# A change to a kernel

A Trainium2 kernel in raw Bass. Each change is traced through the code before it is run; then its result is given, and at the end why.

## The inputs

From the reference program:

~~~python
kernel_name = 'mk_gps_d2_gnn_r8_55d169'
~~~

The reference program's inputs, by name, type and shape:

~~~text
x: float32 [1250, 512]
src: int32 [40000]
dst: int32 [40000]
L0_gnn_W_init: float32 [512, 512]
L0_gnn_W_fwd: float32 [3, 512, 512]
L0_gnn_W_bwd: float32 [3, 512, 512]
L0_gnn_W_self: float32 [3, 512, 1536]
L0_mix_norm_w: float32 [1, 1, 512]
L0_mix_w_qkv: float32 [512, 1536]
L0_mix_mem_kv: float32 [2, 8, 64, 8]
L0_mix_w_out: float32 [512, 512]
L0_mix_b_out: float32 [512]
L0_mix_out_norm_w: float32 [1, 1, 512]
L0_ffn_wg: float32 [512, 8]
L0_ffn_bg: float32 [8]
L0_ffn_w1: float32 [8, 512, 1024]
L0_ffn_w3: float32 [8, 512, 1024]
L0_ffn_w2: float32 [8, 1024, 512]
L1_gnn_Wq: float32 [512, 512]
L1_gnn_bq: float32 [512]
L1_gnn_Wk: float32 [512, 512]
L1_gnn_bk: float32 [512]
L1_gnn_Wv: float32 [512, 512]
L1_gnn_bv: float32 [512]
L1_gnn_Wo: float32 [512, 512]
L1_gnn_bo: float32 [512]
L1_gnn_g0: float32 [512]
L1_gnn_b0: float32 [512]
L1_gnn_g1: float32 [512]
L1_gnn_b1: float32 [512]
L1_gnn_W1: float32 [512, 256]
L1_gnn_bf1: float32 [256]
L1_gnn_W2: float32 [256, 512]
L1_gnn_bf2: float32 [512]
L1_gnn_gn: float32 [512]
L1_gnn_bn: float32 [512]
L1_mix_qkv_w: float32 [512, 1536]
L1_mix_qkv_b: float32 [1536]
L1_mix_ln_g: float32 [512]
L1_mix_ln_b: float32 [512]
L1_mix_out_w: float32 [512, 512]
L1_mix_out_b: float32 [512]
L1_ffn_gate_w: float32 [8, 512]
L1_ffn_w1: float32 [8, 256, 512]
L1_ffn_w2: float32 [8, 512, 256]
L1_ffn_w3: float32 [8, 256, 512]
L1_ffn_sw1: float32 [256, 512]
L1_ffn_sw2: float32 [512, 256]
~~~

## The kernel

This version passes the check below. Parts that the changes do not touch are left out, as marked.

~~~python
import math
from contextlib import ExitStack
import concourse.bass as bass
from concourse import mybir
F32 = mybir.dt.float32
F32R = mybir.dt.float32r
BF16 = mybir.dt.bfloat16
F16 = mybir.dt.float16
I32 = mybir.dt.int32
ALU = mybir.AluOpType
ACT = mybir.ActivationFunctionType
AX = mybir.AxisListType.X
N = 1250
R = 125
T = N // R
D = 512
K = D // 128
# ... lines 18 to 21 left out
NP = 16 * WINDOW
CH = [(0, 418), (418, 416), (834, 416)]
class Stage:
# ... lines 25 to 32 left out
    def sb(self, name, shape, dt=F32):
        return self.ctx.enter_context(self.nc.sbuf_tensor(f"{self.name}_{name}", shape, dt))
    def ps(self, name, shape, dt=F32):
        return self.ctx.enter_context(self.nc.psum_tensor(f"{self.name}_{name}", shape, dt))
    def sem(self, name):
        sem = self.ctx.enter_context(self.nc.semaphore(f"{self.name}_{name}"))
        self.sems.append(sem)
        return sem
    def kept_sem(self, name):
        return self.nc.alloc_semaphore(f"{self.name}_{name}")
    def clear(self):
        for sem in self.sems:
            self.nc.sync.sem_clear(sem)
# ... lines 46 to 49 left out
    def __init__(self, eng, sem, base=0):
        self.eng, self.sem, self.base, self.n = eng, sem, base, 0
# ... lines 52 to 61 left out
    c["ident"] = ctx.enter_context(nc.sbuf_tensor("ident", [128, 128], F32))
# ... lines 63 to 65 left out
        filled, made = s.sem("filled"), s.sem("made")
# ... lines 67 to 78 left out
def stage_adjacency(nc, c, src_t, dst_t, dst_rows, A, AT):
    W = WINDOW
# ... lines 81 to 83 left out
    OB, AB = 3, 3
# ... lines 85 to 113 left out
        zeroed = s.sem("zeroed")
# ... lines 115 to 121 left out
        unit_done = s.sem("unit_done")
# ... lines 123 to 147 left out
            dve.tensor_scalar(diag[:], c["ident"][0:G, 0:G], gmin[:, 0:1], float(NP - W), ALU.mult, ALU.min)\
# ... lines 149 to 274 left out
def products3(pe, out, w, x, first, last):
    (wh, wl), (xh, xl) = w, x
    pe.matmul(out, wh, xh, start=first, stop=False)
    pe.matmul(out, wh, xl, start=False, stop=False)
    return pe.matmul(out, wl, xh, start=False, stop=last)
def rows(t, n=R):
    return slice(t * n, (t + 1) * n)
def row_moments(dve, link, x, stats, mv, arrival=lambda t: None):
# ... lines 283 to 289 left out
def inverse_root(dve, link, y, v, r, factor=1.0):
# ... lines 291 to 310 left out
        tp = s.ps("tp", [128, 2, K, 128])
        hp = s.ps("hp", [128, 4, 512])
# ... lines 313 to 319 left out
        turned = s.sem("turned")
        fm_hi = s.sem("fm_hi")
        fm_ready = s.sem("fm_ready")
        wi_hi = s.sem("wi_hi")
        wi_ready = s.sem("wi_ready")
        h_done = s.sem("h_done")
        h_hi = s.sem("h_hi")
# ... lines 327 to 331 left out
        units = [(ch, m) for ch in range(len(CH)) for m in range(K)]
# ... lines 333 to 404 left out
            def turn(t):
                pe.wait_ge(xn_ready, t + 1)
                if t >= 2:
                    pe.wait_ge(fm_ready, t - 1)
                for k in range(K):
                    p = pe.transpose(tp[:, t % 2, k, 0:R], xs[:, t, k * 128:(k + 1) * 128], c["ident"][0:R, 0:R])
                p.then_inc(turned, 1)
# ... lines 412 to 508 left out
        wo = s.sb("wo", [128, 2, K, D], F32R)
# ... lines 510 to 559 left out
        o_done = s.sem("o_done")
# ... lines 561 to 603 left out
                d = dve.tensor_scalar(diag[:, j, :], c["ident"][:], kmx[:, j:j + 1], None, ALU.mult)
# ... lines 605 to 778 left out
            def turn(t):
                pe.wait_ge(q_ready, t + 1)
                if t >= 2:
                    pe.wait_ge(q_lo, t - 1)
                for j in range(K):
                    p = pe.transpose(qt[:, t % 2, j, 0:R], q[:, t, rows(j, 128)], c["ident"][0:R, 0:R])
                p.then_inc(q_turned, 1)
# ... lines 786 to 798 left out
LAYERS = 3
KC = 3 * K
def stage_fuse(nc, c, w_fwd, w_bwd, w_self_t, wc_dram):
    with Stage(nc, "fuse") as s:
# ... lines 803 to 806 left out
        wo = s.sb("wo", [128, 2, 2, D], F32R)
        acc = s.ps("acc", [128, 4, D])
        raw_in = [[s.sem(f"raw_in{b}{i}") for i in range(3)] for b in range(2)]
# ... lines 810 to 819 left out
        U = 2 * K
# ... lines 821 to 825 left out
            def load(l):
                b = l % 2
                w_self = view(w_self_t[l])
                for i, w in enumerate((w_fwd, w_bwd)):
                    sp.dma_start(wx_raw[:, b, i], view(w[l])).then_inc(raw_in[b][i], 16)
                    sp.dma_start(ws_raw[:, b, part_of(i)], w_self[:, part_of(i)]).then_inc(raw_in[b][i], 16)
                sp.dma_start(ws_raw[:, b, own], w_self[:, own]).then_inc(raw_in[b][2], 16)
# ... lines 833 to 888 left out
        def _(dve):
            for what, l, i in all_steps():
# ... lines 891 to 901 left out
                else:
                    for u in range(i * K, (i + 1) * K):
                        dve.wait_ge(hi_o, l * U + u + 1)
# ... lines 905 to 907 left out
        def _(pe):
            for l in range(LAYERS):
                for u in range(U):
# ... lines 911 to 916 left out
                    for k in range(K):
                        p = products3(pe, acc[:, u % 4, :],
                                      (wx[:, 0, i, k, rows(m, 128)], wx[:, 1, i, k, rows(m, 128)]),
# ... lines 920 to 926 stand in the diff
        hT = s.sb("hT", [128, 2, K, N], F32R)
        z = s.sb("z", [R, 2, T, D], F32R)
        u = s.sb("u", [R, T, D])
# ... lines 930 to 935 stand in the diff
        h_in = [s.sem(f"h_in{j}") for j in range(T // 2)]
        wc_in = [s.sem(f"wc_in{b}") for b in range(2)]
# ... lines 938 to 946 left out
        turned = s.sem("turned")
        h_hi = s.sem("h_hi")
# ... lines 949 to 976 left out
        def _(sp):
# ... lines 978 to 984 left out
            def inputs(j):
                for part in range(2):
# ... lines 987 to 1005 stand in the diff
            def weigh(l, i, t):
# ... lines 1007 to 1032 left out
            def turn(l, t):
                n = turn_no(l, t)
                pe.wait_ge(summed, sum_no(l, 1, t) + 1)
                if n >= 2:
                    pe.wait_ge(h_lo, n - 1)
                for k in range(K):
                    p = pe.transpose(tp[:, n % 2, k, 0:R], u[:, t, rows(k, 128)], c["ident"][0:R, 0:R])
                p.then_inc(turned, 1)
# ... lines 1041 to 1048 left out
        def _(act):
            def lift(g):
# ... lines 1051 to 1053 left out
                act.activation(ab[:, g % AB], (AT, A)[d][:, :, rows(t)], ACT.Copy).then_inc(a_up, 1)
            def weighed(l, i, t):
                w = weigh_no(l, i, t)
                act.wait_ge(w_done, w + 1)
                if i == OWN:
                    if l:
                        act.wait_ge(turned, turn_no(l - 1, t) + 1)
                    act.activation(u[:, t, :], wp[:, w % WB, :], ACT.Copy).then_inc(own_out, 1)
                else:
                    act.activation(z[:, 0, t, :], wp[:, w % WB, :], ACT.Copy).then_inc(z_hi, 1)
            def high(l, t):
                n = turn_no(l, t)
                act.wait_ge(turned, n + 1)
                act.activation(hT[:, 0, :, rows(t)], tp[:, n % 2, :, 0:R], ACT.Relu).then_inc(h_hi, 1)
# ... lines 1068 to 1076 left out
            for t in range(T):
                act.wait_ge(summed, sum_no(LAYERS - 1, 1, t) + 1)
# ... lines 1079 to 1084 stand in the diff
            dve.tensor_scalar(rdeg[:], rdeg[:], 1.0, None, ALU.max).then_inc(deg, 1)
            dve.wait_ge(deg, 3)
            dve.reciprocal(rdeg[:], rdeg[:]).then_inc(deg, 1)
            dve.wait_ge(deg, 4)
            for what, l, i, t in steps():
# ... lines 1090 to 1103 left out
                elif what == "turn":
                    n = turn_no(l, t)
                    dve.wait_ge(h_hi, n + 1)
                    dve.scalar_tensor_tensor(out=hT[:, 1, :, rows(t)], in0=tp[:, n % 2, :, 0:R], scalar=0.0,
# ... lines 1108 to 1119 stand in the diff
    NT = len(terms)
    DEEP = 5
    with Stage(nc, name) as s:
# ... lines 1123 to 1130 left out
        rstd, var, root = (s.sb(n, [R, T]) for n in ("rstd", "var", "root"))
        iota_i = s.sb("iota_i", [R, T, E], I32)
# ... lines 1133 to 1139 stand in the diff
        lgs = s.sb("lgs", [R, T, E])
        lmx = s.sb("lmx", [R, T])
        t1 = s.sb("t1", [R, T, E])
        oh = s.sb("oh", [R, top, T, E])
        sel = s.sb("sel", [R, T, E])
        slots = s.sb("slots", [R, T, E])
        carry = s.sb("carry", [R, T + 1, E])
        mx, sm, id1 = (s.sb(n, [R, T]) for n in ("mx", "sm", "id1"))
        slot_f = s.sb("slot_f", [R, top, T])
# ... lines 1149 to 1154 stand in the diff
        row_e, row_b, left = (s.sb(n, [1, NP]) for n in ("row_e", "row_b", "left"))
        tp = s.ps("tp", [128, 2, K, 128])
        lg = s.ps("lg", [R, T, E])
# ... lines 1158 to 1165 left out
        turned = s.sem("turned")
        fm_hi = s.sem("fm_hi")
        fm_ready = s.sem("fm_ready")
# ... lines 1169 to 1176 left out
        zeroed = s.kept_sem("zeroed")
# ... lines 1178 to 1246 left out
        def _(dve):
# ... lines 1248 to 1321 left out
            dve.sem_inc(sel_ready, 1)
# ... lines 1323 to 1343 left out
            dve.sem_inc(slots_ready, 1)
            link(dve.tensor_tensor(cmp_[:], ends[0:1, :].unsqueeze(1).to_broadcast([1, NP, E]),
# ... lines 1346 to 1351 stand in the diff
            link(dve.tensor_tensor(cmp_[:], cmp_[:], ends[0:1, :].unsqueeze(1).to_broadcast([1, NP, E]), ALU.mult))
            link(dve.tensor_reduce(left[:], cmp_[:], AX, ALU.add))
            link(dve.scalar_tensor_tensor(out=left[:], in0=num[:], scalar=-float(CHUNK), in1=left[:],
                                          op0=ALU.mult, op1=ALU.add))
            link(dve.tensor_scalar(left[:], left[:], CHUNK / 2, 1.0, ALU.is_gt, ALU.add))
            link(dve.tensor_tensor(row_b[:], row_b[:], left[:], ALU.mult))
# ... lines 1358 to 1406 stand in the diff
                for o in range(UNROLL):
                    i = j * UNROLL + o
                    used = eng.value_load(table[0:1, 1, bass.ds(i, 1)], min_val=0, max_val=2)
                    with eng.If(used > 1):
# ... lines 1411 to 1592 stand in the diff
        yt = s.sb("yt", [R, top, T, D])
        xs = s.sb("xs", [R, T, D])
        ex = s.sb("ex", [R, T, D]) if extra is not None else None
        x_in = s.sem("x_in")
        y_in = [s.kept_sem(f"y_in{t}") for t in range(T)]
# ... lines 1598 to 1603 left out
        def _(pool):
            for t in range(T):
                for i in range(top):
                    pool.indirect_dma_start(out=yt[:, i, t, :], out_offset=None, in_=y_dram,
                                            in_offset=bass.IndirectOffsetOnAxis(ap=slot_i[:, i, t:t + 1], axis=0))\
                        .then_inc(y_in[t], 16)
            for t in range(T):
                pool.wait_ge(y_in[t], 16 * top)
# ... lines 1612 to 1645 left out
        tp = s.ps("tp", [128, 2, K, 128])
# ... lines 1647 to 1653 left out
        turned = s.sem("turned")
        scaled = s.sem("scaled")
        fm_hi = s.sem("fm_hi")
        fm_ready = s.sem("fm_ready")
        block = s.block()
        affine = gain is not None
        last = xs if norms % 2 == 0 else xn
# ... lines 1661 to 1737 left out
        tp = s.ps("tp", [128, 4, K, 128])
# ... lines 1739 to 1745 left out
        turned = s.sem("turned")
# ... lines 1747 to 1749 left out
        last = xs if norms % 2 == 0 else xn
# ... lines 1751 to 1810 left out
def stage_heads(nc, c, fm, wq, wk, wv, bq, bk, bv, q_, k_, v_, at_dram, AT):
    with Stage(nc, "heads") as s:
# ... lines 1813 to 1821 left out
        NCH = len(CH)
        per = K * NCH
        units = [(i, m, ch) for m in range(K) for ch in range(NCH) for i in range(2)] + [(2, t, 0) for t in range(T)]
        U = len(units)
# ... lines 1826 to 1891 left out
def stage_attend(nc, c, q_, k_, v_, AT, att):
    PAIRS = 4
# ... lines 1894 to 1911 left out
        units = [(hp, ch, st) for hp in range(PAIRS) for ch in range(len(CH)) for st in range(T)]
        NU = len(units)
# ... lines 1914 to 1987 left out
def stage_att_out(nc, c, att, xn_dram, wo, bo, g1, b1, w1, bf1, w2, bf2, gn, bn, out):
    F = 2
    NCH = len(CH)
# ... lines 1991 to 2012 left out
        tp = s.ps("tp", [128, 2, K, 128])
        x_in = s.sem("x_in")
        v_in = s.sem("v_in")
        raw_in = s.sem("raw_in")
        raw2_in = s.sem("raw2_in")
        w_hi = s.sem("w_hi")
# ... lines 2019 to 2022 left out
        o_done = s.sem("o_done")
# ... lines 2024 to 2027 left out
        turned = s.sem("turned")
# ... lines 2029 to 2196 left out
        raw_in = [s.sem(f"raw_in{i}") for i in range(3)]
        b_in = s.sem("b_in")
        w_hi = s.sem("w_hi")
        w_lo = s.sem("w_lo")
        done = s.sem("done")
        used = s.sem("used")
# ... lines 2203 to 2281 left out
        tp = s.ps("tp", [128, 2, 4, 128])
# ... lines 2283 to 2303 left out
        turned = s.sem("turned")
        t_hi = s.sem("t_hi")
        t_lo = s.sem("t_lo")
        o_done = s.sem("o_done")
# ... lines 2308 to 2363 left out
            def high(n):
                act.wait_ge(f_ready, 2 * n + 2)
                if n >= 2:
                    act.wait_ge(kv_used, n - 1)
                act.activation(f2[:, n % 2, 0], f[:, n % 2].rearrange("p h i c -> p h (i c)"), ACT.Copy).then_inc(f_hi, 1)
# ... lines 2369 to 2432 left out
            def low(t):
                for g in range(2):
                    dve.wait_ge(t_hi, 2 * t + g + 1)
                    dve.tensor_tensor(qT[:, t % 2, 1, 4 * g:4 * g + 4, :], tp[:, g, :, 0:R],
                                      qT[:, t % 2, 0, 4 * g:4 * g + 4, :].bitcast(F32), ALU.subtract).then_inc(t_lo, 1)
# ... lines 2438 to 2465 left out
            def turn(t):
                n = T + t
                for g in range(2):
                    pe.wait_ge(f_ready, 2 * n + 2)
                    if t:
                        pe.wait_ge(t_lo, 2 * (t - 1) + g + 1)
                    for j in range(4):
                        p = pe.transpose(tp[:, g, j, 0:R], f[:, n % 2, 4 * g + j].rearrange("p i c -> p (i c)"),
                                         c["ident"][0:R, 0:R])
                    p.then_inc(turned, 1)
# ... lines 2476 to 2496 left out
        w_hi = s.sem("w_hi")
# ... lines 2498 to 2502 left out
        loads = 1 + (bias is not None)
# ... lines 2504 to 2540 left out
def stage_gelu_hidden(nc, c, fm, w_dram, g2):
    F = 2
    NCH = len(CH)
    U = F * NCH
    with Stage(nc, "shid") as s:
# ... lines 2546 to 2550 left out
        w_hi = s.sem("w_hi")
# ... lines 2552 to 2561 left out
        def _(pe):
            pe.wait_ge(w_lo, 1)
            for u in range(U):
# ... lines 2565 to 2567 left out
                for k in range(K):
                    cols = rows(m, 128)
# ... lines 2570 to 2573 left out
        def _(act):
            act.wait_ge(w_in, 16)
            act.activation(w[:, 0], raw[:], ACT.Copy).then_inc(w_hi, 1)
            for u in range(U):
# ... lines 2578 to 2583 left out
                act.activation(g2[:, 0, m, c0:c0 + cn], val[:, u % 2, 0:cn], ACT.Copy).then_inc(g_hi, 1)
        @block.vector
        def _(dve):
            dve.wait_ge(w_hi, 1)
# ... lines 2588 to 2593 left out
            dve.wait_ge(g_lo, U)
def build(nc, a, out):
# ... lines 2596 to 2601 stand in the diff
    at_dram = dram("at_dram", [R, T, NP], F16)
    x1, xn1, x2, xn2 = (dram(n, [N, D]) for n in ("x1", "xn1", "x2", "xn2"))
    gnn1, lin1, mix1 = (dram(n, [N, D]) for n in ("gnn1", "lin1", "mix1"))
    x3, xn3, shared = (dram(n, [N, D]) for n in ("x3", "xn3", "shared"))
    with ExitStack() as ctx:
        c = constants(nc, ctx)
        def sb(stack, name, shape, dt=F32, side=None):
            return stack.enter_context(nc.sbuf_tensor(name, shape, dt, side=side))
# ... lines 2610 to 2622 left out
        stage_fuse(nc, c, a["L0_gnn_W_fwd"], a["L0_gnn_W_bwd"], a["L0_gnn_W_self"], wc_dram)
        with ExitStack() as left:
# ... lines 2625 to 2639 stand in the diff
                                slot_i, weight, table, token_dram)
                    if extra is not None:
# ... lines 2642 to 2649 left out
        right, left = ExitStack(), ExitStack()
        fm = sb(right, "fm1", [128, K, N], side="right")
# ... lines 2652 to 2655 left out
        AT = sb(left, "AT1", [R, T, NP], F16)
# ... lines 2657 to 2666 left out
        right, left = ExitStack(), ExitStack()
        fm = sb(right, "fm2", [128, 2, K, N], F32R, side="right")
# ... lines 2669 to 2708 left out
~~~

## The check

Each version is built for the chip and then run in the instruction-level simulator with its race detector on. The run must end, and the outputs must be finite and agree with the reference within bounds. A version can fail by a data race, a semaphore race, a deadlock, NaN or inf, wrong values, a read of memory that it has not written, or a refusal by the build. The simulator fills memory that was never written with NaN and refuses most reads of bytes that still belong to an earlier tile.

## Change 1, to the kernel above

~~~diff
--- before.py
+++ after.py
@@ -920,7 +920,7 @@
                                       (ws[:, 0, K * (1 + i) + k, :], ws[:, 1, K * (1 + i) + k, :]),
                                       k == 0, k == K - 1)
                     p.then_inc(done, 1)
-def stage_gnn(nc, c, A, AT, at_dram, wc_dram, ht_dram, h_dram):
+def stage_gnn(nc, c, A, AT, at_dram, wc_dram, ht_dram, h_dram, cleared):
     FWD, OWN, BWD = 0, 1, 2
     WB, GB, AB = 3, 3, 3
     with Stage(nc, "gnn") as s:
@@ -930,6 +930,9 @@
         wc = s.sb("wc", [128, 2, 2, K, D], F32R)
         ab = s.sb("ab", [R, AB, T, R], F32R)
         rdeg = s.sb("rdeg", [R, 2, T])
+        nought = s.sb("nought", [128, 1, D])
+        nought_made = s.sem("nought_made")
+        cleared_all = s.sem("cleared_all")
         wp = s.ps("wp", [R, WB, D])
         gp = s.ps("gp", [R, GB, D])
         tp = s.ps("tp", [128, 2, K, 128])
@@ -987,19 +990,28 @@
                     sp.dma_start(hT[:, part, :, rows(j, 2 * R)].bitcast(F32),
                                  ht_dram[part, :, rows(j, 2 * R)].rearrange("(k p) n -> p k n", p=128))\
                       .then_inc(h_in[j], 16)
+            def clear(n):
+                for ap in cleared:
+                    blocks = ap.shape[0] // 128
+                    first, last = (blocks * (n + j) // (3 * LAYERS - 2) for j in range(2))
+                    part = ap[first * 128:last * 128, :].rearrange("(s p) d -> p s d", p=128)
+                    sp.dma_start(part, nought[:].to_broadcast([128, part.shape[1], D])).then_inc(cleared_all, 16)
             inputs(0)
             weights(0)
             for j in range(1, T // 2):
                 inputs(j)
             weights(1)
             sp.dma_start(at_dram, AT[:]).then_inc(at_out, 16)
+            sp.wait_ge(nought_made, 1)
             for n in range(2, 3 * LAYERS):
                 sp.wait_ge(w_done, (n - 1) * T)
                 weights(n)
+                clear(n - 2)
             for t in range(T):
                 sp.wait_ge(h_up, t + 1)
                 sp.dma_start(h_dram[rows(t), :], u[:, t, :]).then_inc(stored, 16)
             sp.wait_ge(stored, 16 * T)
+            sp.wait_ge(cleared_all, 16 * len(cleared) * (3 * LAYERS - 2))
             sp.wait_ge(at_out, 16)
         @block.tensor
         def _(pe):
@@ -1079,6 +1091,7 @@
                 act.activation(u[:, t, :], u[:, t, :], ACT.Relu).then_inc(h_up, 1)
         @block.vector
         def _(dve):
+            dve.memset(nought[:], 0.0).then_inc(nought_made, 1)
             for d, m in enumerate((A, AT)):
                 dve.tensor_reduce(rdeg[:, d], m[:, :, 0:N], AX, ALU.add).then_inc(deg, 1)
             dve.wait_ge(deg, 2)
@@ -1108,12 +1121,12 @@
                                              in1=hT[:, 0, :, rows(t)].bitcast(F32), op0=ALU.max, op1=ALU.subtract)\
                        .then_inc(h_lo, 1)
 E = 8
-SLOT_ROWS = 105
-SLOT_TILES = 4
+SLOT_ROWS = 128
+SLOT_TILES = 2
 CHUNK = SLOT_ROWS * SLOT_TILES
 CHUNKS = -(-N // CHUNK)
 def max_passes(top):
-    return E + top * N // CHUNK
+    return -(-(E + top * N // CHUNK) // 4) * 4
 NEAR = math.log1p(-0.02)
 def stage_route(nc, c, name, terms, gate_t, gate_b, top, x_out, xn_out, fm, slot_i, weight, table, token_dram):
     NP = max_passes(top)
@@ -1133,7 +1146,7 @@
         iota = s.sb("iota", [R, T, E])
         tok = s.sb("tok", [R, T], I32)
         tri = s.sb("tri", [R, R])
-        zero = s.sb("zero", [SLOT_ROWS, (NP + 1) * SLOT_TILES], I32)
+        zero = s.sb("zero", [SLOT_ROWS, (NP + 2) * SLOT_TILES], I32)
         sc = s.sb("sc", [R, T, E])
         ex = s.sb("ex", [R, T, E])
         masked = s.sb("masked", [R, T, E])
@@ -1149,6 +1162,7 @@
         npass = s.sb("npass", [R, E])
         ends = s.sb("ends", [R, E])
         start = s.sb("start", [R, E])
+        passes = s.sb("passes", [1, 1])
         cmp_ = s.sb("cmp", [1, NP, E])
         num_i = s.sb("num_i", [1, NP], I32)
         num = s.sb("num", [1, NP])
@@ -1346,6 +1360,7 @@
                                    num[:].unsqueeze(2).to_broadcast([1, NP, E]), ALU.is_le))
             link(dve.tensor_reduce(row_e[:], cmp_[:], AX, ALU.add))
             link(dve.tensor_scalar(row_b[:], row_e[:], float(E), None, ALU.is_lt))
+            link(dve.tensor_copy(passes[:], ends[0:1, E - 1:E]))
             link(dve.tensor_tensor(ends[:], count, start[:], ALU.add))
             link(dve.tensor_tensor(cmp_[:], iota[0:1, 0:1, :].to_broadcast([1, NP, E]),
                                    row_e[:].unsqueeze(2).to_broadcast([1, NP, E]), ALU.is_equal))
@@ -1358,49 +1373,63 @@
             link(dve.tensor_scalar(row_e[:], row_e[:], float(E - 1), None, ALU.min))
             link(dve.memset(table[:], 0))
             link(dve.tensor_copy(table[0:1, 0, 0:NP], row_e[:]))
+            link(dve.tensor_copy(table[0:1, 1, NP:NP + 1], passes[:]))
             link(dve.tensor_copy(table[0:1, 1, 0:NP], row_b[:]))
 def stage_experts(nc, c, name, top, F, func, w1, w3, w2, xn_dram, token_dram, table, y_dram):
     NP = max_passes(top)
-    FQ = 2
-    NQ = F // (128 * FQ)
-    UNROLL = 1 if NQ % 2 == 0 else 2
-    NF = FQ * NQ
-    U = SLOT_TILES + 2 * NF
-    RING = 4
-    assert U % RING == 0 and NP % UNROLL == 0
+    FQ = 256
+    KF = FQ // 128
+    NQ = F // FQ
+    RAW, SPLIT = 2, 4
+    UNROLL = max(2, SPLIT // NQ)
+    P = SLOT_TILES * NQ
+    TT = (NP + 2) * SLOT_TILES
+    BIAS = 4
+    assert NP % UNROLL == 0 and (UNROLL * NQ) % SPLIT == 0
     with Stage(nc, name) as s:
-        tok = s.sb("tok", [SLOT_ROWS, SLOT_TILES], I32)
-        xg = s.sb("xg", [SLOT_ROWS, SLOT_TILES, D])
-        fm = s.sb("fm", [128, 2, K, CHUNK], F32R)
-        wa_raw = s.sb("wa_raw", [128, 2, 2, K, FQ * 128])
-        wa = s.sb("wa", [128, 2, 2, 2, K, FQ * 128], F32R)
-        wb_raw = s.sb("wb_raw", [128, 2, FQ, D])
-        wb = s.sb("wb", [128, 2, 2, FQ, D], F32R)
-        g = s.sb("g", [128, 2, CHUNK])
-        hv = s.sb("hv", [128, 2, CHUNK])
-        hT = s.sb("hT", [128, 2, 2, CHUNK], F32R)
-        y = s.sb("y", [SLOT_ROWS, SLOT_TILES, D])
-        zero = s.sb("zero", [SLOT_ROWS, SLOT_TILES, D])
+        tok_rows = s.sb("tok_rows", [TT, 128], I32)
+        tok_f = s.sb("tok_f", [TT, 128])
+        tok = s.sb("tok", [128, TT], I32)
+        now = s.sb("now", [128, 2, SLOT_TILES], I32)
+        xg = s.sb("xg", [128, 2, SLOT_TILES, D])
+        fm = s.sb("fm", [128, 2, 2, K, CHUNK], F32R)
+        raw13 = s.sb("raw13", [128, RAW, K, 2 * FQ])
+        raw2 = s.sb("raw2", [128, RAW, KF, D])
+        w13 = s.sb("w13", [128, SPLIT, 2, K, 2 * FQ], F32R)
+        wo = s.sb("wo", [128, SPLIT, 2, KF, D], F32R)
+        g = s.sb("g", [128, 2, FQ])
+        hv = s.sb("hv", [128, 2, FQ])
+        hT = s.sb("hT", [128, 2, 2, KF, 128], F32R)
+        y = s.sb("y", [128, SLOT_TILES, D])
+        hp = s.ps("hp", [128, 2, 2 * FQ])
+        tp = s.ps("tp", [128, 2, 4, 128])
+        xp = s.ps("xp", [128, 2, K, 128])
+        yp = s.ps("yp", [128, SLOT_TILES, D])
+        tok_in = s.sem("tok_in")
+        tok_f_made = s.sem("tok_f_made")
+        tok_turned = s.sem("tok_turned")
+        tok_made = s.sem("tok_made")
+        gathered = [s.kept_sem(f"gathered{b}") for b in range(2)]
+        picked = s.sem("picked")
+        carried = s.sem("carried")
         zeroed = s.sem("zeroed")
-        ring = s.ps("ring", [128, RING, 512])
-        yp = s.ps("yp", [SLOT_ROWS, SLOT_TILES, D])
-        tok_in = s.kept_sem("tok_in")
-        gathered = s.kept_sem("gathered")
-        carried = s.sem("carried")
-        turned = s.sem("turned")
-        fm_hi = s.sem("fm_hi")
-        fm_ready = s.sem("fm_ready")
-        raw_in = [s.sem(f"raw_in{b}") for b in range(2)]
+        x_turned = s.sem("x_turned")
+        x_hi = s.sem("x_hi")
+        x_ready = s.sem("x_ready")
+        raw_in = [s.sem(f"raw_in{b}") for b in range(RAW)]
         w_hi = s.sem("w_hi")
         w_ready = s.sem("w_ready")
-        unit_done = s.sem("unit_done")
+        h_done = s.sem("h_done")
         g_ready = s.sem("g_ready")
         hv_ready = s.sem("hv_ready")
+        h_turned = s.sem("h_turned")
         h_hi = s.sem("h_hi")
         h_ready = s.sem("h_ready")
-        part_used = s.sem("part_used")
-        y_ready = s.sem("y_ready")
+        o_done = s.sem("o_done")
+        y_act = s.sem("y_act")
+        y_dve = s.sem("y_dve")
         y_out = s.kept_sem("y_out")
+        y_free = s.sem("y_free")
         block = s.block()
         def passes(eng, body):
             with eng.Fori(0, NP // UNROLL) as j:
@@ -1411,182 +1440,240 @@
                         body(i, o, j, SLOT_TILES)
                     with eng.Else():
                         with eng.If(used > 0):
-                            body(i, o, j, SLOT_TILES // 2)
+                            body(i, o, j, 1)
                     eng.nop()
-        def loads(eng, body, otherwise=None):
+        def loads(eng, body):
             with eng.Fori(0, NP // UNROLL) as j:
                 for o in range(UNROLL):
                     i = j * UNROLL + o
                     used = eng.value_load(table[0:1, 1, bass.ds(i, 1)], min_val=0, max_val=2)
                     with eng.If(used > 0):
-                        body(i, o)
-                    if otherwise is not None:
-                        with eng.Else():
-                            otherwise(i)
+                        body(i, o, j)
                     eng.nop()
-        def rows_leave(eng, copy, i, part):
-            eng.wait_ge(part_used, (i + 1) * NF + 2 * FQ)
-            eng.wait_ge(tok_in, i * 16 + 32)
-            copy(y[:, part, :], yp[:, part, :]).then_inc(y_ready, 1)
+        def through(i, n, tiles):
+            return i * P + (n + 1) * (SLOT_TILES // tiles)
+        def two_before(i, n, tiles):
+            return through(i, n - 2, tiles) if n >= 2 else i * P
+        def slot(q, o, ahead=0):
+            return (o * NQ + q + ahead) % SPLIT
         def raw_total(i, o, j, q):
-            return ((j + (o * NQ + q) // 2 if UNROLL == 2 else i * (NQ // 2) + q // 2) + 1) * 48
-        def use_before(n):
-            return n * FQ + FQ
-        def parity(q, o):
-            return (o * NQ + q) % 2
+            n = (j * (UNROLL * NQ // 2) + (o * NQ + q + 2) // 2) if NQ == 1 else (i * (NQ // 2) + (q + 2) // 2)
+            return (n + 1) * 48
         @block.sync
         def _(sp):
             def load(e, q, b):
                 for j, w in enumerate((w1, w3)):
-                    src = w[bass.ds(e, 1), :, q * FQ * 128:(q + 1) * FQ * 128]
-                    sp.dma_start(wa_raw[:, b, j], src.rearrange("e (k p) f -> p (e k) f", p=128)).then_inc(raw_in[b], 16)
-                src = w2[bass.ds(e, 1), q * FQ * 128:(q + 1) * FQ * 128, :]
-                sp.dma_start(wb_raw[:, b], src.rearrange("e (k p) f -> p (e k) f", p=128)).then_inc(raw_in[b], 16)
-            def body(i, o):
-                e = sp.value_load(table[0:1, 0, bass.ds(i, 1)], min_val=0, max_val=E - 1)
-                after = sp.value_load(table[0:1, 0, bass.ds(i + 1, 1)], min_val=0, max_val=E - 1)
-                for q in range(1, NQ + 1):
-                    sp.wait_ge(w_ready, i * NQ + q + 1)
-                    load(e if q < NQ else after, q % NQ, parity(q, o))
-            load(sp.value_load(table[0:1, 0, 0:1], min_val=0, max_val=E - 1), 0, 0)
+                    src = w[bass.ds(e, 1), :, q * FQ:(q + 1) * FQ]
+                    sp.dma_start(raw13[:, b, :, j * FQ:(j + 1) * FQ], src.rearrange("e (k p) f -> p (e k) f", p=128))\
+                      .then_inc(raw_in[b], 16)
+                src = w2[bass.ds(e, 1), q * FQ:(q + 1) * FQ, :]
+                sp.dma_start(raw2[:, b], src.rearrange("e (k p) f -> p (e k) f", p=128)).then_inc(raw_in[b], 16)
+            def expert(i):
+                return sp.value_load(table[0:1, 0, bass.ds(i, 1)], min_val=0, max_val=E - 1)
+            def body(i, o, j):
+                e = expert(i + 4 // NQ)
+                for q in range(NQ):
+                    sp.wait_ge(w_ready, (i * NQ + q + 2) * 2 + 2)
+                    load(e, q, (o * NQ + q) % RAW)
+            sp.dma_start(tok_rows[:], token_dram.rearrange("(t p) a -> t (p a)", p=128)).then_inc(tok_in, 16)
+            for n in range(4):
+                if n >= RAW:
+                    sp.wait_ge(w_ready, (n - RAW) * 2 + 2)
+                load(sp.value_load(table[0:1, 0, n // NQ:n // NQ + 1], min_val=0, max_val=E - 1), n % NQ, n % RAW)
             loads(sp, body)
         @block.gpsimd
         def _(pool):
-            def gather(i):
-                for k in range(SLOT_TILES):
-                    pool.indirect_dma_start(out=xg[:, k, :], out_offset=None, in_=xn_dram,
-                                            in_offset=bass.IndirectOffsetOnAxis(ap=tok[:, k:k + 1], axis=0))\
-                        .then_inc(gathered, 16)
-            def tokens(i):
-                return token_dram[bass.ds(i * CHUNK, CHUNK), :].rearrange("(s p) a -> p (s a)", p=SLOT_ROWS)
-            def rows_of(i):
-                return y_dram[bass.ds(i * CHUNK, CHUNK), :].rearrange("(s p) d -> p s d", p=SLOT_ROWS)
-            def body(i, o):
-                pool.wait_ge(turned, (i + 1) * SLOT_TILES + 1)
-                pool.dma_start(tok[:], tokens(i + 1), allow_slow_non_contiguous=True).then_inc(tok_in, 16)
-                pool.wait_ge(tok_in, i * 16 + 32)
+            def gather(b):
+                for u in range(SLOT_TILES):
+                    pool.indirect_dma_start(out=xg[:, b, u, :], out_offset=None, in_=xn_dram,
+                                            in_offset=bass.IndirectOffsetOnAxis(ap=now[:, b, u:u + 1], axis=0))\
+                        .then_inc(gathered[b], 16)
+            def body(i, o, j):
+                pool.wait_ge(x_turned, (i + 1) * SLOT_TILES)
+                pool.tensor_copy(now[:, o % 2, :], tok[:, bass.ds((i + 2) * SLOT_TILES, SLOT_TILES)]).then_inc(picked, 1)
+                pool.wait_ge(picked, i + 1)
                 carry_wait(pool, c, carried, i + 1)
-                gather(i + 1)
-                pool.wait_ge(gathered, (i + 2) * (16 * SLOT_TILES))
-                pool.wait_ge(y_ready, (i + 1) * 2 + 1)
-                pool.dma_start(rows_of(i), y[:]).then_inc(y_out, 16)
+                gather(o % 2)
+                pool.wait_ge(y_act, i + 2)
+                pool.wait_ge(y_dve, i + 2)
+                pool.dma_start(y_dram[bass.ds(i * CHUNK, CHUNK), :].rearrange("(s p) d -> p s d", p=128), y[:])\
+                    .then_inc(y_out, 16)
+                pool.wait_ge(gathered[o % 2], (j * (UNROLL // 2) + o // 2 + 2) * (16 * SLOT_TILES))
                 pool.wait_ge(y_out, i * 16 + 16)
-            def none(i):
-                pool.dma_start(rows_of(i), zero[:]).then_inc(y_out, 16)
-                pool.wait_ge(y_out, i * 16 + 16)
-            pool.dma_start(tok[:], tokens(0), allow_slow_non_contiguous=True).then_inc(tok_in, 16)
-            pool.wait_ge(tok_in, 16)
-            gather(0)
-            pool.wait_ge(zeroed, 2)
-            loads(pool, body, none)
+                pool.sem_inc(y_free, 1)
+            pool.wait_ge(tok_made, 1)
+            for n in range(2):
+                for u in range(SLOT_TILES):
+                    t = n * SLOT_TILES + u
+                    pool.indirect_dma_start(out=xg[:, n, u, :], out_offset=None, in_=xn_dram,
+                                            in_offset=bass.IndirectOffsetOnAxis(ap=tok[:, t:t + 1], axis=0))\
+                        .then_inc(gathered[n], 16)
+            pool.wait_ge(zeroed, 1)
+            pool.sem_inc(y_free, 1)
+            loads(pool, body)
+            total = pool.value_load(table[0:1, 1, NP:NP + 1], min_val=1, max_val=NP)
+            for b in range(RAW):
+                pool.wait_ge(raw_in[b], (total * (NQ // 2) if NQ % 2 == 0 else (total + (1 - b)) // 2) * 48 + 96)
+            pool.nop()
         @block.tensor
         def _(pe):
-            def body(i, o, j_, tiles):
-                W, per = tiles * SLOT_ROWS, SLOT_TILES // tiles
-                pe.wait_ge(gathered, (i + 1) * (16 * SLOT_TILES))
-                for u in range(tiles):
-                    pe.wait_ge(fm_ready, i * SLOT_TILES + 1)
+            def turn_x(i, b, u):
+                for k in range(K):
+                    p = pe.transpose(xp[:, u, k, :], xg[:, b, u, rows(k, 128)], c["ident"][:])
+                p.then_inc(x_turned, 1)
+            def body(i, o, j, tiles):
+                per = SLOT_TILES // tiles
+                units = [(q, u) for q in range(NQ) for u in range(tiles)]
+                NU = len(units)
+                def hidden(n):
+                    q, u = units[n]
+                    if n == 0:
+                        pe.wait_ge(x_ready, (i + 1) * SLOT_TILES)
                     if u == 0:
-                        pe.wait_ge(h_ready, i * NF + 1)
+                        pe.wait_ge(w_ready, (i * NQ + q) * 2 + 2)
+                    pe.wait_ge(hv_ready, two_before(i, n, tiles) + 1)
+                    w = slot(q, o)
                     for k in range(K):
-                        p = pe.transpose(ring[:, u, k * 128:k * 128 + SLOT_ROWS], xg[:, u, rows(k, 128)],
-                                         c["ident"][0:SLOT_ROWS, 0:SLOT_ROWS])
-                    p.then_inc(turned, per)
-                def hidden(f):
-                    q, b = f // FQ, parity(f // FQ, o)
-                    if f % FQ == 0:
-                        pe.wait_ge(w_ready, i * NQ + q + 1 + 2)
-                    if f == 0:
-                        pe.wait_ge(fm_ready, (i + 1) * SLOT_TILES + 1)
-                    if f >= 2:
-                        pe.wait_ge(hv_ready, i * NF + f - 1 + 1)
-                    for j in range(2):
-                        for k in range(K):
-                            cols = rows(f % FQ, 128)
-                            p = products3(pe, ring[:, (2 * f + j) % RING, 0:W],
-                                          (wa[:, b, j, 0, k, cols], wa[:, b, j, 1, k, cols]),
-                                          (fm[:, 0, k, 0:W], fm[:, 1, k, 0:W]), k == 0, k == K - 1)
-                        p.then_inc(unit_done, 1)
-                def output(f):
-                    b = parity(f // FQ, o)
-                    pe.wait_ge(h_ready, i * NF + f + 1 + 1)
-                    if f == 0:
-                        pe.wait_ge(y_ready, i * 2 + 1)
-                    for u in range(tiles):
-                        p = products3(pe, yp[:, u, :], (hT[:, f % 2, 0, rows(u, SLOT_ROWS)], hT[:, f % 2, 1, rows(u, SLOT_ROWS)]),
-                                      (wb[:, b, 0, f % FQ, :], wb[:, b, 1, f % FQ, :]), f == 0, f == NF - 1)
-                    p.then_inc(part_used, 1)
-                hidden(0)
-                for f in range(NF):
-                    if f + 1 < NF:
-                        hidden(f + 1)
-                    output(f)
+                        p = products3(pe, hp[:, n % 2, :], (fm[:, o % 2, 0, k, rows(u, 128)], fm[:, o % 2, 1, k, rows(u, 128)]),
+                                      (w13[:, w, 0, k, :], w13[:, w, 1, k, :]), k == 0, k == K - 1)
+                    p.then_inc(h_done, per)
+                def turn(n):
+                    pe.wait_ge(hv_ready, through(i, n, tiles) + 1)
+                    pe.wait_ge(h_ready, two_before(i, n, tiles) + 1)
+                    for f in range(KF):
+                        p = pe.transpose(tp[:, n % 2, f, :], hv[:, n % 2, rows(f, 128)], c["ident"][:])
+                    p.then_inc(h_turned, per)
+                def output(n):
+                    q, u = units[n]
+                    pe.wait_ge(h_ready, through(i, n, tiles) + 1)
+                    if q == 0:
+                        pe.wait_ge(y_act, i + 1)
+                        pe.wait_ge(y_dve, i + 1)
+                    w = slot(q, o)
+                    for f in range(KF):
+                        p = products3(pe, yp[:, u, :], (hT[:, n % 2, 0, f, :], hT[:, n % 2, 1, f, :]),
+                                      (wo[:, w, 0, f, :], wo[:, w, 1, f, :]), q == 0 and f == 0, q == NQ - 1 and f == KF - 1)
+                    p.then_inc(o_done, per)
+                for n in range(NU + 2):
+                    if n < NU:
+                        hidden(n)
+                    if 0 <= n - 1 < NU:
+                        turn(n - 1)
+                    if n >= 2:
+                        output(n - 2)
+                    if n == NU // 2:
+                        for v in range(SLOT_TILES):
+                            if v == 0:
+                                pe.wait_ge(gathered[(o + 1) % 2], (j * (UNROLL // 2) + (o + 1) // 2 + 1) * (16 * SLOT_TILES))
+                                pe.wait_ge(x_ready, (i + 1) * SLOT_TILES)
+                            turn_x(i + 1, (o + 1) % 2, v)
+            pe.wait_ge(tok_f_made, 1)
+            pe.transpose(tp[:, 0].rearrange("p a b -> p (a b)")[:, 0:TT], tok_f[:], c["ident"][0:TT, 0:TT]).then_inc(tok_turned, 1)
+            pe.wait_ge(gathered[0], 16 * SLOT_TILES)
+            for u in range(SLOT_TILES):
+                turn_x(0, 0, u)
+            pe.wait_ge(tok_made, 1)
             passes(pe, body)
         @block.scalar
         def _(act):
-            def split_high(b, total, used):
-                act.wait_ge(raw_in[b], total)
-                act.wait_ge(part_used, used)
-                act.activation(wa[:, b, :, 0], wa_raw[:, b], ACT.Copy).then_inc(w_hi, 1)
-                act.activation(wb[:, b, 0], wb_raw[:, b], ACT.Copy).then_inc(w_hi, 1)
-            def body(i, o, j_, tiles):
-                W, per = tiles * SLOT_ROWS, SLOT_TILES // tiles
-                act.wait_ge(unit_done, i * (2 * NF) + 1)
-                for u in range(tiles):
-                    act.wait_ge(turned, i * SLOT_TILES + (u + 1) * per + 1)
-                    act.activation(fm[:, 0, :, rows(u, SLOT_ROWS)],
-                                   ring[:, u, :].rearrange("p (k n) -> p k n", k=K)[:, :, 0:SLOT_ROWS], ACT.Copy)\
-                       .then_inc(fm_hi, per)
-                for f in range(NF):
-                    b = f % 2
-                    act.wait_ge(unit_done, i * (2 * NF) + 2 * f + 1 + 1)
-                    act.wait_ge(hv_ready, i * NF + max(0, f - 1) + 1)
-                    act.activation(g[:, b, 0:W], ring[:, (2 * f) % RING, 0:W], func).then_inc(g_ready, 1)
-                    act.wait_ge(hv_ready, i * NF + f + 1 + 1)
-                    act.wait_ge(part_used, i * NF + max(0, f - 1) + 2 * FQ)
-                    act.activation(hT[:, b, 0, 0:W], hv[:, b, 0:W], ACT.Copy).then_inc(h_hi, 1)
-                    if f % FQ == 0:
-                        q = f // FQ + 1
-                        split_high(parity(q, o), raw_total(i, o, j_, q), use_before(i * NQ + q))
-                rows_leave(act, lambda to, of: act.activation(to, of, ACT.Copy), i, slice(0, tiles // 2))
-            act.wait_ge(zeroed, 2)
-            split_high(0, 48, FQ)
+            def split_high(part, b, w):
+                if part == 0:
+                    a = act.activation(w13[:, w, 0], raw13[:, b], ACT.Copy)
+                else:
+                    a = act.activation(wo[:, w, 0], raw2[:, b], ACT.Copy)
+                a.then_inc(w_hi, 1)
+            def x_high(b, u):
+                act.activation(fm[:, b, 0, :, rows(u, 128)], xp[:, u], ACT.Copy).then_inc(x_hi, 1)
+            def body(i, o, j, tiles):
+                per = SLOT_TILES // tiles
+                units = [(q, u) for q in range(NQ) for u in range(tiles)]
+                NU = len(units)
+                def high(n):
+                    act.wait_ge(h_turned, through(i, n, tiles) + 1)
+                    act.wait_ge(o_done, two_before(i, n, tiles) + BIAS)
+                    act.activation(hT[:, n % 2, 0], tp[:, n % 2, 0:KF, :], ACT.Copy).then_inc(h_hi, per)
+                for n, (q, u) in enumerate(units):
+                    act.wait_ge(h_done, through(i, n, tiles))
+                    act.wait_ge(hv_ready, two_before(i, n, tiles) + 1)
+                    act.activation(g[:, n % 2, :], hp[:, n % 2, 0:FQ], func).then_inc(g_ready, per)
+                    if n:
+                        high(n - 1)
+                    if n == NU // 2:
+                        for v in range(SLOT_TILES):
+                            act.wait_ge(x_turned, (i + 1) * SLOT_TILES + v + 1)
+                            x_high((o + 1) % 2, v)
+                    if n == NU - 1:
+                        high(n)
+                    for part in ((0, 1) if tiles == 1 else (u,)):
+                        act.wait_ge(raw_in[(o * NQ + q) % RAW], raw_total(i, o, j, q))
+                        act.wait_ge(o_done, i * P + 2 * q - 2 + BIAS)
+                        split_high(part, (o * NQ + q) % RAW, slot(q, o, 2))
+                act.wait_ge(o_done, through(i, NU - 1, tiles) + BIAS)
+                act.wait_ge(y_free, i + 1)
+                act.activation(y[:, 0, :], yp[:, 0, :], ACT.Copy).then_inc(y_act, 1)
+            for n in range(2):
+                act.wait_ge(raw_in[n], 48)
+                for part in range(2):
+                    split_high(part, n, n)
+            for u in range(SLOT_TILES):
+                act.wait_ge(x_turned, u + 1)
+                x_high(0, u)
+            act.wait_ge(zeroed, 1)
             passes(act, body)
         @block.vector
         def _(dve):
+            dve.wait_ge(tok_in, 16)
+            dve.tensor_copy(tok_f[:], tok_rows[:]).then_inc(tok_f_made, 1)
+            dve.wait_ge(tok_turned, 1)
+            dve.tensor_copy(tok[:], tp[:, 0].rearrange("p a b -> p (a b)")[:, 0:TT]).then_inc(tok_made, 1)
             dve.memset(y[:], 0.0).then_inc(zeroed, 1)
-            dve.memset(zero[:], 0.0).then_inc(zeroed, 1)
-            for sem in (turned, unit_done, hv_ready, h_ready, fm_ready, y_ready, carried):
+            for sem in (hv_ready, h_ready, h_turned, y_act, y_dve, carried):
                 dve.sem_inc(sem, 1)
-            dve.sem_inc(w_ready, 2)
-            dve.sem_inc(part_used, 2 * FQ)
-            def split_low(b, made):
+            dve.sem_inc(o_done, BIAS)
+            def split_low(part, b, w, made):
                 dve.wait_ge(w_hi, made)
-                dve.tensor_tensor(wa[:, b, :, 1], wa_raw[:, b], wa[:, b, :, 0].bitcast(F32), ALU.subtract)
-                dve.tensor_tensor(wb[:, b, 1], wb_raw[:, b], wb[:, b, 0].bitcast(F32), ALU.subtract).then_inc(w_ready, 1)
-            def body(i, o, j_, tiles):
-                W, per = tiles * SLOT_ROWS, SLOT_TILES // tiles
-                for u in range(tiles):
-                    dve.wait_ge(fm_hi, i * SLOT_TILES + (u + 1) * per)
-                    dve.tensor_tensor(fm[:, 1, :, rows(u, SLOT_ROWS)],
-                                      ring[:, u, :].rearrange("p (k n) -> p k n", k=K)[:, :, 0:SLOT_ROWS],
-                                      fm[:, 0, :, rows(u, SLOT_ROWS)].bitcast(F32), ALU.subtract).then_inc(fm_ready, per)
-                for f in range(NF):
-                    b = f % 2
-                    dve.wait_ge(g_ready, i * NF + f + 1)
-                    dve.wait_ge(unit_done, i * (2 * NF) + 2 * f + 2 + 1)
-                    dve.wait_ge(h_ready, i * NF + max(0, f - 1) + 1)
-                    dve.tensor_tensor(hv[:, b, 0:W], g[:, b, 0:W], ring[:, (2 * f + 1) % RING, 0:W], ALU.mult)\
-                       .then_inc(hv_ready, 1)
-                    dve.wait_ge(h_hi, i * NF + f + 1)
-                    dve.tensor_tensor(hT[:, b, 1, 0:W], hv[:, b, 0:W], hT[:, b, 0, 0:W].bitcast(F32), ALU.subtract)\
-                       .then_inc(h_ready, 1)
-                    if f % FQ == 0:
-                        q = f // FQ + 1
-                        split_low(parity(q, o), (i * NQ + q + 1) * 2)
-                rows_leave(dve, dve.tensor_copy, i, slice(tiles // 2, tiles))
-            dve.wait_ge(zeroed, 2)
-            split_low(0, 2)
+                if part == 0:
+                    d = dve.tensor_tensor(w13[:, w, 1], raw13[:, b], w13[:, w, 0].bitcast(F32), ALU.subtract)
+                else:
+                    d = dve.tensor_tensor(wo[:, w, 1], raw2[:, b], wo[:, w, 0].bitcast(F32), ALU.subtract)
+                d.then_inc(w_ready, 1)
+            def x_low(b, u):
+                dve.tensor_tensor(fm[:, b, 1, :, rows(u, 128)], xp[:, u],
+                                  fm[:, b, 0, :, rows(u, 128)].bitcast(F32), ALU.subtract).then_inc(x_ready, 1)
+            def body(i, o, j, tiles):
+                per = SLOT_TILES // tiles
+                units = [(q, u) for q in range(NQ) for u in range(tiles)]
+                NU = len(units)
+                def low(n):
+                    dve.wait_ge(h_hi, through(i, n, tiles))
+                    dve.tensor_tensor(hT[:, n % 2, 1], tp[:, n % 2, 0:KF, :], hT[:, n % 2, 0].bitcast(F32), ALU.subtract)\
+                       .then_inc(h_ready, per)
+                for n, (q, u) in enumerate(units):
+                    dve.wait_ge(g_ready, through(i, n, tiles))
+                    dve.wait_ge(h_turned, two_before(i, n, tiles) + 1)
+                    dve.tensor_tensor(hv[:, n % 2, :], g[:, n % 2, :], hp[:, n % 2, FQ:], ALU.mult).then_inc(hv_ready, per)
+                    if n:
+                        low(n - 1)
+                    if n == NU // 2:
+                        for v in range(SLOT_TILES):
+                            dve.wait_ge(x_hi, (i + 1) * SLOT_TILES + v + 1)
+                            x_low((o + 1) % 2, v)
+                    if n == NU - 1:
+                        low(n)
+                    for part in ((0, 1) if tiles == 1 else (u,)):
+                        split_low(part, (o * NQ + q) % RAW, slot(q, o, 2), (i * NQ + q + 2) * 2 + part + 1)
+                dve.wait_ge(o_done, through(i, NU - 1, tiles) + BIAS)
+                dve.wait_ge(y_free, i + 1)
+                if tiles == 1:
+                    dve.sem_inc(y_dve, 1)
+                else:
+                    dve.tensor_copy(y[:, 1, :], yp[:, 1, :]).then_inc(y_dve, 1)
+            for n in range(2):
+                for part in range(2):
+                    split_low(part, n, n, 2 * n + part + 1)
+            for u in range(SLOT_TILES):
+                dve.wait_ge(x_hi, u + 1)
+                x_low(0, u)
             passes(dve, body)
 def stage_combine(nc, c, name, top, x_dram, y_dram, slot_i, weight, extra, out):
     with Stage(nc, name) as s:
@@ -2596,6 +2683,7 @@
     def dram(name, shape, dt=F32):
         return nc.dram_tensor(name, shape, dt).ap()
     x_mixed = dram("x_mixed", [N, D])
+    y_drams = [dram(f"y{layer}", [max_passes(top) * CHUNK, D]) for layer, top in enumerate((2, 1))]
     h_dram = dram("h_dram", [N, D])
     ht_dram = dram("ht_dram", [2, D, N])
     wc_dram = dram("wc_dram", [LAYERS, 2, KC * 128, D])
@@ -2625,15 +2713,15 @@
             A = sb(left, "A", [R, T, N], F16)
             AT = sb(left, "AT", [R, T, NP], F16)
             stage_adjacency(nc, c, a["src"], a["dst"], a["dst_rows"], A, AT)
-            stage_gnn(nc, c, A, AT, at_dram, wc_dram, ht_dram, h_dram)
+            stage_gnn(nc, c, A, AT, at_dram, wc_dram, ht_dram, h_dram, y_drams)
         def experts(layer, top, F, func, terms, gate, gate_b, w1, w3, w2, x_sum, xn, extra, dst):
             slots = max_passes(top) * CHUNK
-            token_dram = dram(f"token{layer}", [slots + CHUNK, 1], I32)
-            y_dram = dram(f"y{layer}", [slots, D])
+            token_dram = dram(f"token{layer}", [slots + 2 * CHUNK, 1], I32)
+            y_dram = y_drams[layer]
             with ExitStack() as left:
                 slot_i = sb(left, f"slot{layer}", [R, top, T], I32)
                 weight = sb(left, f"weight{layer}", [R, top, T])
-                table = sb(left, f"table{layer}", [1, 2, max_passes(top) + 1], I32)
+                table = sb(left, f"table{layer}", [1, 2, max_passes(top) + 4], I32)
                 with ExitStack() as inner:
                     fm = sb(inner, f"fm_route{layer}", [128, 2, K, N], F32R)
                     stage_route(nc, c, f"route{layer}", terms, gate, gate_b, top, x_sum, xn, fm,
~~~

### Trace

1. The hunks, in order.
- `stage_gnn`: adds `cleared`, `nought` (2048 B) and two semaphores. `clear(n)` zeroes both `y_drams`.
- Constants: `CHUNK` = 256; `NP` = 20 (top 2) and 12 (top 1).
- `stage_route`: `zero` becomes `[SLOT_ROWS, (NP + 2) * SLOT_TILES]`, and `passes` is copied into `table[0,1,NP]`.
- `stage_experts`: rewritten, with new buffers, PSUM `hp`, `tp`, `xp`, `yp`, and new counts on five engines. The `none` branch and its `zero` are removed.
- `build`: `y_drams` moves up, `token_dram` gets slots+512 rows, `table` is NP+4 wide.

2. Clearing. y0 has 40 blocks and y1 has 24. n = 0..6 gives bounds 0,5,11,17,22,28,34,40 for y0, which are disjoint and complete. `sp.wait_ge(nought_made, 1)` precedes the first read. The 14 DMAs give 224 = `16 * len(cleared) * 7`. The DMA page of the Trainium skill, "DMA: Bandwidth & Descriptors", allows a source that repeats. Passes not taken now find zeros in `y_dram`, which replaces `none`.

3. Route. Passes needed are at most 8+9 = 17 ≤ 20 and 8+4 = 12. `passes` is copied under `link` before `ends` is overwritten. `row_b` is nonzero exactly when `num < ends[E-1]`, so taken passes are 0..total-1. `left > CHUNK / 2` = 128 matches one tile. `zero` holds 128×44 = 5632 = 5120+512 rows. The zeroing DMA and `carry_wait` are left out.

4. Space. PSUM is 2+2+2+2 = 8 banks, one bank per slot. SBUF: `w13` 65536, `wo` 32768, `fm` and `raw13` 16384 each, `xg` and `raw2` 8192 each, the rest about 14 KB, about 161 KB in all. The outer tensors are left out, so no total can be formed. `F` is also left out. `expert(i + 4 // NQ)` names chunk c+4 correctly for NQ = 1, 2, 4, where UNROLL is 4, 2, 2; then `o % 2` = i % 2 and both NP divide. The largest `table` index is NP+3, inside NP+4.

5. Tokens. The chain is `tok_in` 16, `tok_f_made`, transpose into `tp[:, 0]` columns 0:TT, `tok_turned`, `tok_made`. Row t·128+p lands at `tok[p, t]`, the layout of the store `"(s p) d -> p s d"`. `pe.wait_ge(tok_made, 1)` stands before `turn(0)` reuses that bank. The last pool slice ends at (NP+1)·2+2 = TT. Pool touches SBUF only.

6. Gathers. Pass m is gather ⌊m/2⌋+1 of slot m%2, worth 32.
- PE pass 0 waits `gathered[1]` ≥ 32, pass 1 `gathered[0]` ≥ 64, pass 2 `gathered[1]` ≥ 64; each matches.
- Can a later gather fill the count, or overwrite `xg` early? Pool body i waits `x_turned` ≥ 2(i+1), the value after `turn_x(i)`, which follows PE's wait on that slot. It cannot.
- `now[:, o % 2]` was last read in body i-2, which passed its `gathered` wait. `picked` ≥ i+1 orders the copy before the gather.

7. `xp` and `fm`. `turn_x(i+1)` follows `x_ready` ≥ 2(i+1), so all earlier `x_low` reads are done. ACT waits `x_turned` 3, 4 in pass 0, and DVE waits `x_hi` 3, 4. Does `x_high` overwrite `fm[:, (o+1)%2]` under pass i-1's `hidden`? ACT has already waited `h_done` ≥ `through(i, n)` > iP, which covers them, and DVE inherits this through `x_hi`. `hidden(0)` of pass i+1 waits `x_ready` ≥ 2(i+2).

8. Unit pipeline, NQ = 2, tiles = 2, P = 4, preset 1 on `hv_ready`, `h_ready`, `h_turned`.
- `hidden(2)` reuses `hp` slot 0 after `hv_ready` ≥ 2, unit 0's product. DVE reads that bank only after `g_ready`, so ACT has left it.
- `turn(2)` waits `hv_ready` ≥ 4 and `h_ready` ≥ 2.
- The `hv` write for n = 2 waits `h_turned` ≥ 2.
- `high(2)` waits `o_done` ≥ 1+4, and `low` follows through `h_hi`.
- For n < 2, `two_before` = iP covers the whole previous pass.
- With tiles = 1, `per` = 2 brings every counter to (i+1)P as well.

The PSUM page of the Trainium skill, "PSUM — Partial Sum Buffer", warns that when two groups open at once in one bank and quadrant both start, the first group's next matmul overwrites its partial sum. The groups in `yp[:, 0]` and `yp[:, 1]` interleave in different banks, each starting at `q == 0 and f == 0`. Each DVE instruction has at most one PSUM input.

9. Weights, chunk c = i·NQ+q. `w_ready` reaches 2c+2 after chunk c, which is PE's wait.
- SP loads chunk c+4 into raw slot c%2 after (c+2)·2+2, once chunk c+2 is split.
- `raw_total` for c = 0 is 96 (chunk 2, second load of slot 0). For NQ = 1, i = 5 (j = 1, o = 1) it is (2+1+1)·48 = 192, chunk 7, the fourth odd load.
- Slot (c+2)%4 held chunk c-2. Its outputs end at `o_done` = 2(c-1)+4 = `i * P + 2 * q - 2 + BIAS`. The Trainium skill page "TensorE: Matmul & The Clock Gate" states that matmuls finish in program order, so the `hidden` reads of `w13` are covered too.
- DVE's `(c + 2) * 2 + part + 1` gives 5 and 6 for c = 0, after the prologue's 4.

10. The tail. total·NQ+4 chunks are loaded. For even NQ each slot gets total·NQ/2+2 loads. For NQ = 1, total = 5 loads chunks 0..8: five even, (6//2)·48+96 = 240, and four odd, (5//2)·48+96 = 192. Both waits are met exactly. The Trainium skill does not say how `//` on a loaded value is lowered.

11. `y`. Memset, `zeroed`, then pool's `y_free` = 1 orders the first ACT and DVE writes. Pool body i waits `y_act` and `y_dve` ≥ i+2, stores, waits `y_out` ≥ 16i+16, and raises `y_free` to i+2. `output` at q = 0 waits both counters ≥ i+1 before rewriting `yp`. Can the bare `dve.sem_inc(y_dve, 1)` overtake the previous copy's increment? It follows `y_free` ≥ i+1, which follows pool's wait for `y_dve` ≥ i+1, so no. With one tile, `y[:, 1]` holds zeros or older finite rows.

12. Is there a cycle?
- ACT unit n needs `turn(n-1)` and `turn_x` from PE step n. These need `hv_ready` of n-1, `low(n-2)`, and a gather issued in pool body i-1 ahead of its `y_act` wait.
- `high(NU-1)` needs PE step NU, which needs DVE's last product, issued before its `low`.
- NU = 1 runs `hidden`, `turn_x`, `x_high`, `turn`, `high`, `low`, `output`, each waiting on an earlier item.
- ACT's `raw_in` wait for chunk c+2 needs chunk c split, done two chunks earlier.

13. Weighing. Every printed count closes, and no fault follows from the printed lines. The riskiest new access is ACT's rewrite of `w13` and `wo` slot (c+2)%4, closed by `act.wait_ge(o_done, i * P + 2 * q - 2 + BIAS)`. The open items are unseen: `F`, the SBUF total, the zeroing DMA, `carry_wait`, and the builder's handling of the dynamic pool slice and the register division. The version is expected to pass.

Verdict before the run: it passes the check (chance of passing: 66 in 100).

### Result

The version passed the check. It also gave the right result on a Trainium2 chip.

## Why change 1 passed

A near version failed with a data race:

~~~text
PsumBankConflict: PSUM bank conflict (core 0): DVE READ(experts0_yp) and the earlier Activation READ(experts0_yp) both use PSUM bank 6, partitions 0-31, and nothing orders them: the earlier instruction is Activation instruction #391 and engine DVE is only synchronized with Activation instructions through #390.
Prior Instruction I-11355 : ACT Activation wait:S[experts0_y_out]>=R[Activation_tmp_11352] out=[dt.float32@experts0_y_set:[[1024, 128], [1, 256]]] in=[dt.float32@experts0_yp_set:[[1024, 128], [1, 256]], 0, 1, 0] func=ActivationFunctionType.Copy  update:S[experts0_y_act]++1
[cut]
~~~

From that version to this one (the hunks that bear on the fault; 12 others are left out):

~~~diff
--- before.py
+++ after.py
@@ -1602,9 +1610,6 @@
                         split_high(part, (o * NQ + q) % RAW, slot(q, o, 2))
                 act.wait_ge(o_done, through(i, NU - 1, tiles) + BIAS)
-                act.wait_ge(y_out, i * 16 + 1)
-                if tiles == 1:
-                    act.activation(y[:, 0, 0:FQ], yp[:, 0, 0:FQ], ACT.Copy).then_inc(y_act, 1)
-                else:
-                    act.activation(y[:, 0, :], yp[:, 0, :], ACT.Copy).then_inc(y_act, 1)
+                act.wait_ge(y_free, i + 1)
+                act.activation(y[:, 0, :], yp[:, 0, :], ACT.Copy).then_inc(y_act, 1)
             for n in range(2):
                 act.wait_ge(raw_in[n], 48)
@@ -1659,7 +1664,7 @@
                         split_low(part, (o * NQ + q) % RAW, slot(q, o, 2), (i * NQ + q + 2) * 2 + part + 1)
                 dve.wait_ge(o_done, through(i, NU - 1, tiles) + BIAS)
-                dve.wait_ge(y_out, i * 16 + 1)
+                dve.wait_ge(y_free, i + 1)
                 if tiles == 1:
-                    dve.tensor_copy(y[:, 0, FQ:], yp[:, 0, FQ:]).then_inc(y_dve, 1)
+                    dve.sem_inc(y_dve, 1)
                 else:
                     dve.tensor_copy(y[:, 1, :], yp[:, 1, :]).then_inc(y_dve, 1)
~~~

The tightest place is the evacuation of `yp` at the end of each pass, where ScalarE and VectorE both read PSUM after waiting only on `o_done` and `y_free`, neither on the other. `yp` is `[128, SLOT_TILES, D]` in fp32, so each `yp[:, u, :]` is 512 × 4 = 2048 B, one whole bank. With two tiles ACT copies `yp[:, 0, :]` and DVE copies `yp[:, 1, :]`, two different banks. With one tile only `yp[:, 0]` holds a result; ACT copies all of it, and DVE runs `dve.sem_inc(y_dve, 1)` without touching PSUM. That branch keeps the version right.

The near version split the one-tile copy by columns: ACT read `yp[:, 0, 0:FQ]` and DVE read `yp[:, 0, FQ:]`. The message names an ACT Copy of 256 columns of `experts0_yp` updating `experts0_y_act`, which is the `0:FQ` copy, against a DVE read in the same bank 6, likely the `FQ:` copy, the one DVE read of that bank at that point. The rule comes from the Trainium skill, "PSUM — Partial Sum Buffer": two engines in one bank and quadrant collide, read against read and at disjoint columns included. The message agrees with it. The near version on a chip: not run.

The trace in hindsight. No step decided it alone. Step 4 ("one bank per slot") and step 8 (`yp[:, 0]` and `yp[:, 1]` in different banks) hold the needed facts, and step 11 closed the counts on `y_free`, `y_act` and `y_dve`. Step 11 never tested ACT's read of `yp` against DVE's, and examined `dve.sem_inc(y_dve, 1)` only as an increment; step 13 named the `w13` and `wo` rewrite as riskiest. Steps 3, 4 and 10 rested on left-out lines or unknowns: the zeroing DMA, `carry_wait`, `F`, the outer SBUF tensors, `//` on a loaded value. The build and run settle these and the dynamic pool slice for the sizes used.

To carry over. Where a change has ScalarE and VectorE both evacuate a PSUM tensor, work out the bank and quadrant each reads in every branch, the short one-tile branch included. Disjoint columns of one bank and quadrant need the two engines' reads ordered, for example by a wait, or a single reader.
